# Per-step order of exp units, PV groups and projection jobs on PE and ACT, and the turned-max round trip through DRAM moved from the SP queue to the ACT queue

A Trainium2 kernel in raw Bass, reviewed for correctness before it was run.

## The reference

~~~python
import numpy as np
import jax
import jax.numpy as jnp
def _softmax(x, axis=-1):
    return jax.nn.softmax(x, axis=axis)
def _gelu(x):
    return jax.nn.gelu(x, approximate=True)
def _silu(x):
    return jax.nn.silu(x)
def _sigmoid(x):
    return jax.nn.sigmoid(x)
def _layernorm(x, axis=-1, eps=1e-05):
    m = jnp.mean(x, axis=axis, keepdims=True)
    v = jnp.var(x, axis=axis, keepdims=True)
    return (x - m) / jnp.sqrt(v + eps)
def _scatter_add(tgt, idx, src, axis=0):
    return tgt.at[idx].add(src)
def _segment_sum(src, seg, n):
    return jax.ops.segment_sum(src, seg, n)
kernel_name = 'mk_recurrent_d1_jaxref_r8_1c3831'
def setup_inputs(seed: int=0):
    np.random.seed(seed)
    _w = jnp.asarray
    def _L0_attn_setup():
        import jax, jax.numpy as jnp
        import numpy as np
        B, S, E, H, ML = (4, 128, 128, 16, 256)
        HD = E // H
        def _layernorm(x, g, b, eps=1e-05):
            m = x.mean(-1, keepdims=True)
            v = ((x - m) ** 2).mean(-1, keepdims=True)
            return (x - m) * jax.lax.rsqrt(v + eps) * g + b
        def _causal_mask(size, rel_pos):
            flipped = jnp.flip(rel_pos[:, :size], -1)
            neg_inf = jnp.full((rel_pos.shape[0], size), -jnp.inf, rel_pos.dtype)
            padded = jnp.concatenate([flipped, neg_inf], axis=-1)
            idx = jnp.arange(size)[None, :] - jnp.arange(size)[:, None] + size - 1
            return padded[:, idx]
        key = jax.random.key(seed)
        ks = jax.random.split(key, 8)
        s = 0.02
        return {'x': jax.random.normal(ks[0], (B, S, E), dtype=jnp.float32), 'rel_pos': jax.random.normal(ks[1], (H, ML), dtype=jnp.float32), 'in_proj_w': jax.random.normal(ks[2], (3 * E, E), dtype=jnp.float32) * s, 'in_proj_b': jnp.zeros((3 * E,), jnp.float32), 'out_w': jax.random.normal(ks[3], (E, E), dtype=jnp.float32) * s, 'out_b': jnp.zeros((E,), jnp.float32), 'w1': jax.random.normal(ks[4], (4 * E, E), dtype=jnp.float32) * s, 'b1': jnp.zeros((4 * E,), jnp.float32), 'w2': jax.random.normal(ks[5], (E, 4 * E), dtype=jnp.float32) * s, 'b2': jnp.zeros((E,), jnp.float32), 'ln1_g': jnp.ones((E,), jnp.float32), 'ln1_b': jnp.zeros((E,), jnp.float32), 'ln2_g': jnp.ones((E,), jnp.float32), 'ln2_b': jnp.zeros((E,), jnp.float32)}
    _L0_attn_in = _L0_attn_setup()
    def _L0_ffn_setup():
        import jax, jax.numpy as jnp
        import numpy as np
        DIM = 128
        def _reference_tuple_inner(x, W_r, W_k, W_v, mu_r, mu_k):
            B, T, C = x.shape
            x_prev = jnp.concatenate([jnp.zeros((B, 1, C), x.dtype), x[:, :-1, :]], axis=1)
            xr = mu_r * x + (1.0 - mu_r) * x_prev
            xk = mu_k * x + (1.0 - mu_k) * x_prev
            r = jax.nn.sigmoid(jnp.einsum('btc,dc->btd', xr, W_r))
            k = jnp.einsum('btc,dc->btd', xk, W_k)
            k_act = jnp.square(jax.nn.relu(k))
            out = r * jnp.einsum('btc,dc->btd', k_act, W_v)
            new_state = x[:, -1, :]
            return (out, new_state)
        key = jax.random.key(seed)
        ks = jax.random.split(key, 6)
        B, T, C = (8, 256, DIM)
        x = jax.random.normal(ks[0], (B, T, C), dtype=jnp.float32)
        s = 1.0 / np.sqrt(C)
        W_r = jax.random.uniform(ks[1], (C, C), jnp.float32, -s, s)
        W_k = jax.random.uniform(ks[2], (C, C), jnp.float32, -s, s)
        W_v = jax.random.uniform(ks[3], (C, C), jnp.float32, -s, s)
        mu_r = jax.random.uniform(ks[4], (C,), jnp.float32)
        mu_k = jax.random.uniform(ks[5], (C,), jnp.float32)
        return {'x': x, 'W_r': W_r, 'W_k': W_k, 'W_v': W_v, 'mu_r': mu_r, 'mu_k': mu_k}
    _L0_ffn_in = _L0_ffn_setup()
    _d = {'L0_attn_x': _L0_attn_in['x'], 'L0_attn_rel_pos': _L0_attn_in['rel_pos'], 'L0_attn_in_proj_w': _L0_attn_in['in_proj_w'], 'L0_attn_in_proj_b': _L0_attn_in['in_proj_b'], 'L0_attn_out_w': _L0_attn_in['out_w'], 'L0_attn_out_b': _L0_attn_in['out_b'], 'L0_attn_w1': _L0_attn_in['w1'], 'L0_attn_b1': _L0_attn_in['b1'], 'L0_attn_w2': _L0_attn_in['w2'], 'L0_attn_b2': _L0_attn_in['b2'], 'L0_attn_ln1_g': _L0_attn_in['ln1_g'], 'L0_attn_ln1_b': _L0_attn_in['ln1_b'], 'L0_attn_ln2_g': _L0_attn_in['ln2_g'], 'L0_attn_ln2_b': _L0_attn_in['ln2_b'], 'L0_ffn_W_r': _L0_ffn_in['W_r'], 'L0_ffn_W_k': _L0_ffn_in['W_k'], 'L0_ffn_W_v': _L0_ffn_in['W_v'], 'L0_ffn_mu_r': _L0_ffn_in['mu_r'], 'L0_ffn_mu_k': _L0_ffn_in['mu_k']}
    _x0 = _d['L0_attn_x']
    _d['L0_attn_x'] = jax.random.normal(jax.random.fold_in(jax.random.key(seed), 1), (32, 256, 128), dtype=_x0.dtype)
    del _x0
    return _d
def reference(L0_attn_x, L0_attn_rel_pos, L0_attn_in_proj_w, L0_attn_in_proj_b, L0_attn_out_w, L0_attn_out_b, L0_attn_w1, L0_attn_b1, L0_attn_w2, L0_attn_b2, L0_attn_ln1_g, L0_attn_ln1_b, L0_attn_ln2_g, L0_attn_ln2_b, L0_ffn_W_r, L0_ffn_W_k, L0_ffn_W_v, L0_ffn_mu_r, L0_ffn_mu_k):
    def _L0_attn_ref(x, rel_pos, in_proj_w, in_proj_b, out_w, out_b, w1, b1, w2, b2, ln1_g, ln1_b, ln2_g, ln2_b):
        import jax, jax.numpy as jnp
        import numpy as np
        B, S, E, H, ML = (4, 128, 128, 16, 256)
        HD = E // H
        def _layernorm(x, g, b, eps=1e-05):
            m = x.mean(-1, keepdims=True)
            v = ((x - m) ** 2).mean(-1, keepdims=True)
            return (x - m) * jax.lax.rsqrt(v + eps) * g + b
        def _causal_mask(size, rel_pos):
            flipped = jnp.flip(rel_pos[:, :size], -1)
            neg_inf = jnp.full((rel_pos.shape[0], size), -jnp.inf, rel_pos.dtype)
            padded = jnp.concatenate([flipped, neg_inf], axis=-1)
            idx = jnp.arange(size)[None, :] - jnp.arange(size)[:, None] + size - 1
            return padded[:, idx]
        b, s, e = x.shape
        xn = _layernorm(x, ln1_g, ln1_b)
        qkv = xn @ in_proj_w.T + in_proj_b
        q, k, v = jnp.split(qkv, 3, axis=-1)
        q = q.reshape(b, s, H, HD).transpose(0, 2, 1, 3)
        k = k.reshape(b, s, H, HD).transpose(0, 2, 1, 3)
        v = v.reshape(b, s, H, HD).transpose(0, 2, 1, 3)
        mask = _causal_mask(s, rel_pos)
        scores = jnp.einsum('bhqd,bhkd->bhqk', q, k) / np.sqrt(HD) + mask[None]
        attn = jax.nn.softmax(scores, axis=-1)
        o = jnp.einsum('bhqk,bhkd->bhqd', attn, v)
        o = o.transpose(0, 2, 1, 3).reshape(b, s, e)
        att_out = o @ out_w.T + out_b
        x = x + att_out
        xm = _layernorm(x, ln2_g, ln2_b)
        mlp = jax.nn.relu(xm @ w1.T + b1) @ w2.T + b2
        return x + mlp
    def _L0_ffn_ref(x, W_r, W_k, W_v, mu_r, mu_k):
        import jax, jax.numpy as jnp
        import numpy as np
        DIM = 128
        def _reference_tuple_inner(x, W_r, W_k, W_v, mu_r, mu_k):
            B, T, C = x.shape
            x_prev = jnp.concatenate([jnp.zeros((B, 1, C), x.dtype), x[:, :-1, :]], axis=1)
            xr = mu_r * x + (1.0 - mu_r) * x_prev
            xk = mu_k * x + (1.0 - mu_k) * x_prev
            r = jax.nn.sigmoid(jnp.einsum('btc,dc->btd', xr, W_r))
            k = jnp.einsum('btc,dc->btd', xk, W_k)
            k_act = jnp.square(jax.nn.relu(k))
            out = r * jnp.einsum('btc,dc->btd', k_act, W_v)
            new_state = x[:, -1, :]
            return (out, new_state)
        return _reference_tuple_inner(x, W_r, W_k, W_v, mu_r, mu_k)[0]
    x = L0_attn_x
    xn = _layernorm(x, axis=-1)
    s = _L0_attn_ref(xn, L0_attn_rel_pos, L0_attn_in_proj_w, L0_attn_in_proj_b, L0_attn_out_w, L0_attn_out_b, L0_attn_w1, L0_attn_b1, L0_attn_w2, L0_attn_b2, L0_attn_ln1_g, L0_attn_ln1_b, L0_attn_ln2_g, L0_attn_ln2_b)
    g = _silu(_L0_ffn_ref(xn, L0_ffn_W_r, L0_ffn_W_k, L0_ffn_W_v, L0_ffn_mu_r, L0_ffn_mu_k))
    x = x + s * g
    return x
_drawn_inputs = setup_inputs
def setup_inputs(seed=0):
    import zlib
    import numpy as np
    out = dict(_drawn_inputs(seed))
    spreads = {'L0_attn_in_proj_b': (0.0, 0.8),
     'L0_attn_out_b': (0.0, 0.8),
     'L0_attn_b1': (0.0, 0.8),
     'L0_attn_b2': (0.0, 0.8),
     'L0_attn_ln1_g': (1.0, 0.6),
     'L0_attn_ln1_b': (0.0, 0.8),
     'L0_attn_ln2_g': (1.0, 0.6),
     'L0_attn_ln2_b': (0.0, 0.8)}
    factors = {'L0_attn_rel_pos': 8.0,
     'L0_attn_in_proj_w': 8.0,
     'L0_attn_out_w': 8.0,
     'L0_attn_w1': 8.0,
     'L0_attn_w2': 8.0,
     'L0_ffn_W_r': 6.229,
     'L0_ffn_mu_r': 8.0}
    for name, (base, spread) in spreads.items():
        noise = np.random.default_rng([zlib.crc32(name.encode()), seed]).standard_normal(out[name].shape)
        drawn = base * np.exp(spread * noise) if base else spread * noise
        out[name] = jnp.asarray(drawn.astype(out[name].dtype))
    for name, factor in factors.items():
        out[name] = (out[name] * factor).astype(out[name].dtype)
    return out
~~~

## The kernel before

This version passed the check below.

Parts that the change does not touch are left out, as marked.

~~~python
from contextlib import ExitStack
import numpy as np
import concourse.bass as bass
from concourse import mybir
BATCHES, SEQ, EMB, HEADS = 32, 256, 128, 16
HEAD_DIM = EMB // HEADS
TILE = 128
TT = SEQ // TILE
HIDDEN = 4 * EMB
FT = HIDDEN // TILE
EPS = 1e-5
MASKED = -1e30
QSCALE = HEAD_DIM ** -0.5
BLOCKS = 3
STACK_DMAS = 16 * 2 * BLOCKS
PAIR_ROWS = 6 * HEAD_DIM
A_ROWS = 96
M_ROW = 96
B_ROWS = M_ROW + 2
HALF = HEADS // 2
GROUP = 4
GROUPS = HEADS // GROUP
UNITS = 3 * GROUPS
UNIT_AT = {4 * g + i: 3 * g + n for g in range(GROUPS) for n, i in enumerate((0, 1, 3))}
ADDED = ()
UNROLL = 4
C_WQKV = 0
C_WO = C_WQKV + 3 * EMB
C_W1 = C_WO + EMB
C_W2 = C_W1 + HIDDEN
C_WR = C_W2 + HIDDEN
C_WK = C_WR + EMB
C_WV = C_WK + EMB
C_ID = C_WV + EMB
C_BO = C_ID + EMB
C_B2 = C_BO + EMB
C_BQ = C_B2 + EMB
C_BK = C_BQ + 1
C_B1 = C_BK + 1
C_G1 = C_B1 + FT
C_L1 = C_G1 + 1
C_G2 = C_L1 + 1
C_L2 = C_G2 + 1
C_MR = C_L2 + 1
C_MK = C_MR + 1
C_BV = C_MK + 1
C_ALL = C_BV + 1
# ... lines 48 to 50 left out
ALU = mybir.AluOpType
ACT = mybir.ActivationFunctionType
# ... lines 53 to 55 left out
class Batch:
# ... lines 57 to 62 left out
    def index(self):
        return self.first if self.turn is None else self.turn * UNROLL + self.first
    def slot(self, n):
        return self.first % n
def count(per, b, extra):
    n = per * b.first + extra
    assert b.turn is None or n > 0, "a wait in the loop must be above zero"
    return n if b.turn is None else b.turn * (UNROLL * per) + n
def count2(per, b, extra):
    n = per * (b.first // 2) + extra
    assert b.turn is None or n > 0, "a wait in the loop must be above zero"
    return n if b.turn is None else b.turn * (UNROLL // 2 * per) + n
def wait(eng, sem, value):
    if isinstance(value, int) and value <= 0:
        return
    eng.wait_ge(sem, value)
def group_heads(grp):
    return [grp // 2 * HALF + 2 * j + grp % 2 for j in range(GROUP)]
def hold(eng, passed):
    eng.sem_inc(passed, 1)
# ... lines 83 to 92 left out
JOBS = [("xT", 0, 0), ("max1", 1, 2), ("qk", 1, 0), ("oT", 0, 3), ("v", 1, 0), ("onT", 0, 3), ("k", 1, 0),
        ("att", 0, 3), ("max0", 1, 1), ("r", 0, 0), ("y", 1, 0), ("x2T", 0, 3), ("up0", 1, 3), ("up1", 0, 3),
        ("down", 1, 3)]
BANK = {name: bank for name, bank, _ in JOBS}
def gated_block(nc, x, consts, rel_kq, rel_qk, out):
    parts_dram = nc.dram_tensor("parts_dram", (2, 2, 3, HEAD_DIM, HEADS, SEQ), BF16).ap()
    max_dram = nc.dram_tensor("max_dram", (2, 2, 2, HALF * TT * TILE), BF16).ap()
    with ExitStack() as ctx:
        def sb(name, shape, dt=F32):
            return ctx.enter_context(nc.sbuf_tensor(name, shape, dt))
        def pb(name, shape, dt=F32):
            return ctx.enter_context(nc.psum_tensor(name, shape, dt))
        def sem(name):
            return ctx.enter_context(nc.semaphore(name))
# ... lines 107 to 127 left out
        qk32 = sb("qk32", [128, 2, SEQ])
        rest = sb("rest", [128, 2, SEQ])
        parts = sb("parts", [128, 2, 2, 3, SEQ], BF16)
        vst = sb("vst", [128, 4, TT, HEADS, 32])
# ... lines 132 to 184 left out
        s_qkhi = sem("s_qkhi")
        s_rest = sem("s_rest")
        s_mid = sem("s_mid")
        s_low = sem("s_low")
        s_pout = sem("s_pout")
# ... lines 190 to 197 left out
        s_yps = sem("s_yps")
        s_y2 = sem("s_y2")
        s_thy = sem("s_thy")
        s_thq = sem("s_thq")
        s_gate = sem("s_gate")
        s_sA = sem("s_sA")
# ... lines 204 to 206 left out
        s_mps = [sem(f"s_mps{h}") for h in range(2)]
        s_mT = [sem(f"s_mT{h}") for h in range(2)]
        s_mout = [sem(f"s_mout{h}") for h in range(2)]
        s_min = [[sem(f"s_min{i}{h}") for h in range(2)] for i in range(2)]
        s_sB = sem("s_sB")
        s_add = sem("s_add")
        s_exp = sem("s_exp")
        s_pv = sem("s_pv")
        s_osb = sem("s_osb")
        s_oTps = sem("s_oTps")
        s_rsum = sem("s_rsum")
# ... lines 218 to 238 left out
        FREED = {"max1": (s_mT[1], 1, 1), "xT": (s_xT, 1, 1), "oT": (s_on, 1, 1), "qk": (s_qkhi, 1, 1),
                 "onT": (s_onT, 1, 1), "att": (s_x1, 1, 1), "v": (s_v, 1, 1), "max0": (s_mT[0], 1, 1),
                 "k": (s_krelu, 1, 1), "x2T": (s_xmT, 1, 1), "up0": (s_h, 2, 1), "up1": None,
                 "down": (s_s1, 1, 2), "r": (s_thr, 1, 1), "y": (s_y2, 1, 1)}
        def bank_free(eng, name, s):
            at = [j[0] for j in JOBS].index(name)
            back = [(j, 0) for j in JOBS[:at][::-1]] + [(j, n) for n in range(1, 4) for j in JOBS[::-1]]
            for (other, bank, lag), steps in back:
                b = s.minus(lag + steps)
                if bank == JOBS[at][1] and b.live():
                    if FREED[other]:
                        done, per, which = FREED[other]
                        wait(eng, done, count(per, b, which))
                    return
        def col(c):
# ... lines 254 to 258 left out
        def _(sp):
            xv = x.rearrange("b (t p) e -> b p t e", p=TILE)
            ov = out.rearrange("b (t p) e -> b p t e", p=TILE)
            sp.dma_start(xin[:, 0], xv[0]).then_inc(s_xin[0], 16)
            sp.dma_start(cst[:], consts).then_inc(s_cst, 16)
            sp.dma_start(relA[:], rel_qk).then_inc(s_rela, 16)
            sp.dma_start(relB[:], rel_kq).then_inc(s_relb, 16)
            def stack_half(b, h):
                p = b.slot(2)
                heads = slice(h * HALF, h * HALF + HALF)
                sp.wait_ge(s_pout, count(16, b, 16))
                hold(sp, s_passs)
                wait(sp, s_sB, count(12, b.minus(2), 6 * h + 6))
                if h == 0:
                    wait(sp, s_init, 1 if b.first < 2 and b.turn is None else 0)
                for block in range(BLOCKS):
                    n, row = BLOCKS - block, (3 * block - block * (block - 1) // 2) * HEAD_DIM
                    rows = slice(row, row + n * HEAD_DIM)
                    sp.dma_start(qst[rows, p, heads, :], parts_dram[p, 0, 0:n, :, heads, :].rearrange(
                        "c d h q -> (c d) (h q)")).then_inc(s_st[p][h], 16)
                    sp.dma_start(kst[rows, p, heads, :], parts_dram[p, 1, block:block + 1, :, heads, :].rearrange(
                        "c d h q -> c d (h q)").to_broadcast([n, HEAD_DIM, HALF * SEQ])).then_inc(s_st[p][h], 16)
            def max_half(b, h):
                p = b.slot(2)
                dst = max_dram[p, h].rearrange("c (n q) -> (c n) q", q=TILE)
                sp.wait_ge(s_mT[h], count(1, b, 1))
                sp.dma_start(dst, maxT[:, h, :]).then_inc(s_mout[h], 16)
                sp.wait_ge(s_mout[h], count(16, b, 16))
                sp.dma_start(qst[M_ROW:M_ROW + 2, p, h * HALF:(h + 1) * HALF, :],
                             max_dram[p, h].rearrange("c (h q) -> c h q", q=SEQ)).then_inc(s_min[p][h], 16)
            def step(s):
                n, f, a, b, c = stages(s)
                if n.live() and (n.first > 0 or n.turn is not None):
                    wait(sp, s_xn, count(1, n, -1))
                    hold(sp, s_passs)
                    sp.dma_start(xin[:, n.slot(2)], xv[n.index()]).then_inc(s_xin[n.slot(2)], 16)
                if b.live():
                    max_half(b, 1)
                if c.live():
                    sp.dma_start(xc[:, c.slot(2)], xv[c.index()]).then_inc(s_xc[c.slot(2)], 16)
                if f.live():
                    p = f.slot(2)
                    sp.wait_ge(s_low, count(1, f, 1))
                    hold(sp, s_passs)
                    wait(sp, s_st[p][1], count2(STACK_DMAS, f, 0))
                    sp.dma_start(parts_dram[p].rearrange("i c d h q -> (d h) (i c) q"),
                                 parts[:, p].rearrange("p i c q -> p (i c) q")).then_inc(s_pout, 16)
                    stack_half(f, 0)
                if a.live():
                    max_half(a, 0)
                if c.live():
                    sp.wait_ge(s_yo, count(1, c, 1))
                    hold(sp, s_passs)
                    sp.dma_start(ov[c.index()], yo[:, c.slot(2)]).then_inc(s_out[c.slot(2)], 16)
                if f.live():
                    stack_half(f, 1)
                if c.live():
                    sp.wait_ge(s_out[c.slot(2)], count2(16, c, 16))
                    hold(sp, s_passs)
            each_step(sp, step)
            for o in s_out:
                sp.wait_ge(o, 16 * BATCHES // 2)
        @block.gpsimd
        def _(pool):
            nc.gpsimd.memset(neghalf[:], -0.5).then_inc(s_initp, 1)
            nc.gpsimd.memset(xn0T[:, :, 0:1], 0.0).then_inc(s_initp, 1)
            def init_v():
                nc.gpsimd.memset(vst[:], 0.0).then_inc(s_initp, 1)
# ... lines 327 to 330 left out
            def step(s):
                n, f, a, b, c = stages(s)
                if c.live():
                    pool.wait_ge(s_cst, 16)
                    nc.gpsimd.tensor_tensor(xb[:], xn0[:, c.slot(4)], spread(C_BO), ALU.add).then_inc(s_xb, 1)
                if f.live():
                    p = f.slot(2)
                    pool.wait_ge(s_xT, count(1, f, 1))
                    wait(pool, s_xrk, count(1, f, 0))
                    nc.gpsimd.tensor_tensor(dx[:], xn0T[:, p, 1:SEQ + 1], xn0T[:, p, 0:SEQ],
                                            ALU.subtract).then_inc(s_dx, 1)
                    pool.wait_ge(s_qkhi, count(1, f, 1))
                    nc.gpsimd.tensor_tensor(rest[:], qk32[:], parts[:, p, :, 0], ALU.subtract).then_inc(s_rest, 1)
                    pool.wait_ge(s_mid, count(1, f, 1))
                    nc.gpsimd.tensor_tensor(parts[:, p, :, 2], rest[:], parts[:, p, :, 1],
                                            ALU.subtract).then_inc(s_low, 1)
                if f.live():
                    pool.wait_ge(s_krelu, count(1, f, 1))
                    wait(pool, s_yps, count(1, f, 0))
                    nc.gpsimd.tensor_tensor(kact[:], krelu[:], krelu[:], ALU.mult).then_inc(s_kact, 1)
                if c.live():
# ... lines 352 to 366 left out
                if n.live():
# ... lines 368 to 384 left out
                    for t in range(TT):
                        ins = nc.gpsimd.tensor_scalar(xn0[:, n.slot(4), t], xin[:, n.slot(2), t], nm[:, t:t + 1],
                                                      rs0[:, t:t + 1], ALU.add, ALU.mult)
                        ins.then_inc(s_xa, 1)
# ... lines 389 to 391 left out
                    for t in range(TT):
                        ins = nc.gpsimd.tensor_scalar(xh[:, n.slot(2), t], xn0[:, n.slot(4), t], rs1[:, t:t + 1],
                                                      1.0, ALU.mult, ALU.mult)
                    ins.then_inc(s_xn, 1)
                if s.first == -1 and s.turn is None:
                    init_v()
                if f.live():
                    pool.wait_ge(s_thy, count(1, f, 1))
                    hold(pool, s_passp)
                    nc.gpsimd.tensor_scalar(thq[:], thy[:], 0.25, 0.25, ALU.mult, ALU.add).then_inc(s_thq, 1)
                    pool.wait_ge(s_thq, count(1, f, 1))
                    nc.gpsimd.tensor_tensor(gate[:, f.slot(4)], thq[:], y2[:], ALU.mult).then_inc(s_gate, 1)
                if c.live():
                    pool.wait_ge(s_s1, count(1, c, 2))
                    nc.gpsimd.tensor_tensor(s2[:], s1[:], gate[:, c.slot(4)], ALU.mult).then_inc(s_s2, 1)
                    pool.wait_ge(s_s2, count(1, c, 1))
                    pool.wait_ge(s_xc[c.slot(2)], count2(16, c, 16))
                    nc.gpsimd.tensor_tensor(yo[:, c.slot(2)], s2[:].rearrange("p (t e) -> p t e", t=TT),
                                            xc[:, c.slot(2)], ALU.add).then_inc(s_yo, 1)
            each_step(pool, step)
        @block.scalar
        def _(act):
            def exp_unit(b, u):
                if u in ADDED:
                    act.wait_ge(s_add, count(len(ADDED), b, ADDED.index(u) + 1))
                else:
                    act.wait_ge(s_sB, count(12, b, u + 1))
                wait(act, s_pv, count(4, b, u // 3 - 1))
                nc.scalar.activation(prob[:, u % 6], psB[u % 3][:], ACT.Exp).then_inc(s_exp, 1)
            def turned_max(b, h):
                bank = psP[BANK[f"max{h}"]]
                act.wait_ge(s_mps[h], count(1, b, 1))
                wait(act, s_mout[h], count(16, b, 0))
                nc.scalar.activation(maxT[:, h, :], bank[0:2 * HALF * TT, 0:TILE // 2].bitcast(BF16),
                                     ACT.Copy).then_inc(s_mT[h], 1)
            def step(s):
                n, f, a, b, c = stages(s)
                def units(*us):
                    for u in us:
                        if b.live():
                            exp_unit(b, u)
                if s.first == 0 and s.turn is None:
                    act.wait_ge(s_cst, 16)
                    act.wait_ge(s_initp, 2)
                    act.wait_ge(s_bqs, 1)
                units(0)
                if f.live():
                    p = f.slot(2)
                    ps = psP[BANK["xT"]]
                    act.wait_ge(s_xTps, count(1, f, 1))
                    wait(act, s_xrk, count(1, f, -1))
                    wait(act, s_dx, count(1, f, -1))
                    nc.scalar.activation(xn0T[:, p, 1:SEQ + 1], ps[:, 0:SEQ], ACT.Copy)
                    nc.scalar.activation(xn1T[:, p], ps[:, SEQ:2 * SEQ], ACT.Identity, scale=col(C_G1),
                                         bias=col(C_L1)).then_inc(s_xT, 1)
                units(1)
                if b.live():
                    turned_max(b, 1)
                if c.live():
                    act.wait_ge(s_pv, count(4, c, 4))
                    nc.scalar.activation(osb[:], psO[:], ACT.Copy).then_inc(s_osb, 1)
                units(2)
                if f.live():
                    ps = psP[BANK["qk"]]
                    act.wait_ge(s_qkps, count(1, f, 1))
                    wait(act, s_rest, count(1, f, 0))
                    wait(act, s_pout, count(16, f.minus(1), 0))
                    for q_dst, k_dst in ((qk32[:, 0], qk32[:, 1]), (parts[:, p, 0, 0], parts[:, p, 1, 0])):
                        nc.scalar.activation(q_dst, ps[:, 0:SEQ], ACT.Identity, scale=QSCALE, bias=bqs[:])
                        ins = nc.scalar.activation(k_dst, ps[:, SEQ:2 * SEQ], ACT.Identity, bias=col(C_BK))
                    ins.then_inc(s_qkhi, 1)
                units(3)
                if f.live():
                    if f.first == 0 and f.turn is None:
                        act.wait_ge(s_initp, 5)
                    act.wait_ge(s_vps, count(1, f, 1))
                    dst = vst[:, f.slot(4)].rearrange("p t h w -> p (t h w)")
                    dst = bass.AP(dst.tensor, dst.offset,
                                  [list(dst.ap[0]), [64, TT * HEADS // 2], [32 + HEAD_DIM, 2], [1, HEAD_DIM]])
                    nc.scalar.activation(dst, psP[BANK["v"]][:, 0:SEQ].rearrange("p (m g w) -> p m g w", g=2, w=8),
                                         ACT.Copy).then_inc(s_v, 1)
                units(4)
                if c.live():
                    act.wait_ge(s_onTps, count(1, c, 1))
                    nc.scalar.activation(onT[:], psP[BANK["onT"]][:, 0:SEQ], ACT.Identity,
                                         bias=col(C_BV)).then_inc(s_onT, 1)
                if f.live():
                    act.wait_ge(s_rest, count(1, f, 1))
                    nc.scalar.activation(parts[:, p, :, 1], rest[:], ACT.Copy).then_inc(s_mid, 1)
                units(5)
                if f.live():
                    act.wait_ge(s_kps, count(1, f, 1))
                    wait(act, s_kact, count(1, f, 0))
                    nc.scalar.activation(krelu[:], psP[BANK["k"]][:, 0:SEQ], ACT.Relu).then_inc(s_krelu, 1)
                units(6, 7)
                if a.live():
                    turned_max(a, 0)
                if f.live():
                    act.wait_ge(s_rps, count(1, f, 1))
                    wait(act, s_y2, count(1, f, 0))
                    nc.scalar.activation(thr[:], psP[BANK["r"]][:, 0:SEQ], ACT.Tanh, scale=0.5).then_inc(s_thr, 1)
                units(8)
                if c.live():
                    act.wait_ge(s_x2Tps, count(1, c, 1))
                    nc.scalar.activation(xmT[:], psP[BANK["x2T"]][:, 0:SEQ], ACT.Identity, scale=col(C_G2),
                                         bias=col(C_L2)).then_inc(s_xmT, 1)
                if f.live():
                    act.wait_ge(s_y2, count(1, f, 1))
                    wait(act, s_thq, count(1, f, 0))
                    nc.scalar.activation(thy[:], y2[:], ACT.Tanh, scale=0.25).then_inc(s_thy, 1)
                units(9)
                for i in range(2):
                    if c.live():
                        act.wait_ge(s_upps, count(2, c, i + 1))
                        for j in range(2):
                            k = 2 * i + j
                            ins = nc.scalar.activation(hT[:, k], psP[BANK[f"up{i}"]][:, j * SEQ:(j + 1) * SEQ],
                                                       ACT.Relu, bias=col(C_B1 + k))
                        ins.then_inc(s_h, 1)
                    units(10 + i)
            each_step(act, step)
        @block.vector
        def _(dve):
            def init_stacks():
                nc.vector.memset(qst[:].bitcast(F32), 0.0).then_inc(s_initv, 1)
                nc.vector.memset(kst[:].bitcast(F32), 0.0).then_inc(s_initv, 1)
                dve.wait_ge(s_initv, 2)
                nc.vector.memset(kst[M_ROW:M_ROW + 2], 1.0).then_inc(s_init, 1)
                nc.vector.tensor_copy(identb[:], ident).then_inc(s_init, 1)
                nc.vector.tensor_copy(identr[:], ident).then_inc(s_init, 1)
            def init_rel():
                dve.wait_ge(s_relb, 16)
                nc.vector.tensor_copy(relBh[:], relB[:]).then_inc(s_relh, 1)
                dve.wait_ge(s_relh, 1)
                nc.vector.tensor_tensor(relBl[:], relB[:], relBh[:].bitcast(F32), ALU.subtract).then_inc(s_relh, 1)
            def ttr(b, h):
                bank = psA[h % 2]
                dve.wait_ge(s_sA, count(16, b, h + 1))
                hold(dve, s_passd)
                for t in range(TT):
                    s = bank[:, 0:TILE] if t == 0 else bank[:, TILE:TILE + SEQ]
                    ins = nc.vector.tensor_tensor_reduce(
                        out=s, in0=s, in1=relA[:, h, SEQ - (t + 1) * TILE:SEQ], scale=1.0, scalar=MASKED,
                        op0=ALU.add, op1=ALU.max, accum_out=mx[:, h, t:t + 1])
                ins.then_inc(s_ttr, 1)
            def add_rel(b, u):
                heads, width = unit_heads(u)
                bank = psB[u % 3][:].rearrange("p (n q) -> p n q", q=width)
# ... lines 540 to 542 left out
            def max_parts(b, h):
                m = mx[:, h * HALF:(h + 1) * HALF, :].rearrange("p h t -> p (h t)")
                dve.wait_ge(s_ttr, count(16, b, (h + 1) * HALF))
                wait(dve, s_mps[h], count(1, b, 0))
                nc.vector.tensor_scalar(mparts[:, h, 0], m, -1.0, None, ALU.mult).then_inc(s_mhi, 1)
                dve.wait_ge(s_mhi, count(2, b, h + 1))
# ... lines 549 to 556 left out
                for t in range(TT):
                    ins = nc.vector.bn_aggr(mvt[:, t], st[:, t])
                ins.then_inc(s_done, 1)
            def step(s):
                n, f, a, b, c = stages(s)
                if s.first == -1 and s.turn is None:
                    nc.vector.memset(s1[:], 0.0).then_inc(s_s1, 1)
                    dve.wait_ge(s_cst, 16)
                    nc.vector.tensor_scalar(bqs[:], col(C_BQ), QSCALE, None, ALU.mult).then_inc(s_bqs, 1)
                if s.first == 0 and s.turn is None:
                    init_stacks()
                    init_rel()
                if s.first == 1 and s.turn is None:
                    dve.wait_ge(s_rela, 16)
                def heads(*hs):
                    for h in hs:
                        if a.live():
                            ttr(a, h)
                        if b.live() and UNIT_AT.get(h) in ADDED:
                            add_rel(b, UNIT_AT[h])
                heads(0, 1, 2, 3)
                if f.live():
                    p = f.slot(2)
                    dve.wait_ge(s_dx, count(1, f, 1))
                    wait(dve, s_rps, count(1, f, 0))
                    prev = xn0T[:, p, 0:SEQ]
                    nc.vector.scalar_tensor_tensor(out=xkT[:], in0=dx[:], scalar=col(C_MK), in1=prev,
                                                   op0=ALU.mult, op1=ALU.add)
                    nc.vector.scalar_tensor_tensor(out=xrT[:], in0=dx[:], scalar=col(C_MR), in1=prev,
                                                   op0=ALU.mult, op1=ALU.add).then_inc(s_xrk, 1)
                heads(4)
                if c.live():
                    o = psP[BANK["oT"]][:].rearrange("p (m w) -> p m w", w=32)
                    sums = o[:, :, 16:32].rearrange("p m (g w) -> p m g w", g=2)[:, :, :, 0]
                    outs = o[:, :, 0:16].rearrange("p m (g w) -> p m g w", g=2)
                    dve.wait_ge(s_oTps, count(1, c, 1))
                    nc.vector.reciprocal(rsum[:].rearrange("p (m g) -> p m g", g=2), sums).then_inc(s_rsum, 1)
                    dve.wait_ge(s_rsum, count(1, c, 1))
# ... lines 595 to 602 left out
                if c.live():
                    dve.wait_ge(s_attps, count(1, c, 1))
                    dve.wait_ge(s_xb, count(1, c, 1))
                    nc.vector.tensor_tensor(x1[:], psP[BANK["att"]][:, 0:SEQ].rearrange("p (t e) -> p t e", t=TT),
                                            xb[:], ALU.add).then_inc(s_x1, 1)
                    dve.wait_ge(s_x1, count(1, c, 1))
                    layer_stats(x1, stats2, mv2, s_st2, s_mv2, count(1, c, 1))
                heads(9, 10)
                if f.live():
                    dve.wait_ge(s_yps, count(1, f, 1))
                    dve.wait_ge(s_thr, count(1, f, 1))
                    wait(dve, s_gate, count(1, f, 0))
                    nc.vector.scalar_tensor_tensor(out=y2[:], in0=thr[:], scalar=1.0, in1=psP[BANK["y"]][:, 0:SEQ],
                                                   op0=ALU.add, op1=ALU.mult).then_inc(s_y2, 1)
                if n.live():
                    dve.wait_ge(s_xin[n.slot(2)], count2(16, n, 16))
                    wait(dve, s_ln, count(7, n, 0))
                    layer_stats(xin[:, n.slot(2)], stats, mv, s_stats, s_mv, count(1, n, 1))
                heads(11, 12, 13, 14, 15)
                if a.live():
# ... lines 623 to 630 left out
        def _(pe):
            def a_unit(b, h):
                p, bank = b.slot(2), psA[h % 2]
                if h % HALF == 0:
                    pe.wait_ge(s_st[p][h // HALF], count2(STACK_DMAS, b, STACK_DMAS))
                wait(pe, s_ttr, count(16, b, h - 1))
                nc.tensor.matmul(bank[:, 0:TILE], qst[0:A_ROWS, p, h, 0:TILE], kst[0:A_ROWS, p, h, 0:TILE],
                                 start=True, stop=True)
                nc.tensor.matmul(bank[:, TILE:TILE + SEQ], qst[0:A_ROWS, p, h, TILE:SEQ], kst[0:A_ROWS, p, h, :],
                                 start=True, stop=True).then_inc(s_sA, 1)
            def b_unit(b, u):
                p, grp, i = b.slot(2), u // 3, u % 3
                bank = psB[i]
                if u % 6 == 0:
                    pe.wait_ge(s_min[p][u // 6], count2(16, b, 16))
                wait(pe, s_exp, count(12, b, u - 2))
                heads, width = unit_heads(u)
                for n, rel in enumerate((relBh, relBl) if u not in ADDED else ()):
                    nc.tensor.matmul(bank[:], identr[:], rel[:, heads[0]:heads[-1] + 1:2, 0:width],
                                     start=(n == 0), stop=False, skip_group_check=True)
                keys = slice(0, TILE) if i < 2 else slice(TILE, SEQ)
                for j, h in enumerate(heads):
                    ins = nc.tensor.matmul(bank[:, j * width:(j + 1) * width], kst[0:B_ROWS, p, h, keys],
                                           qst[0:B_ROWS, p, h, SEQ - width:SEQ],
                                           start=(j == 0 and u in ADDED),
                                           stop=(j == len(heads) - 1), skip_group_check=True)
                ins.then_inc(s_sB, 1)
            def pv(b, grp):
                if grp == 0:
                    pe.wait_ge(s_v, count(1, b, 1))
                    wait(pe, s_osb, count(1, b, 0))
                pe.wait_ge(s_exp, count(12, b, 3 * grp + 3))
                u, gg = grp // 2, grp % 2
                for kt in range(TT):
                    for j in range(GROUP):
                        w = vst[:, b.slot(4), kt, group_heads(grp)[j], :]
                        if kt == 0:
                            o = psO[32 * j:32 * j + 32, u * SEQ:(u + 1) * SEQ]
                            pr = prob[:, 3 * gg + j // 2, (j % 2) * SEQ:(j % 2 + 1) * SEQ]
                        else:
                            o = psO[32 * j:32 * j + 32, u * SEQ + TILE:(u + 1) * SEQ]
                            pr = prob[:, 3 * gg + 2, j * TILE:(j + 1) * TILE]
                        ins = nc.tensor.matmul(o, w, pr, start=(gg == 0 and kt == 0), stop=(gg == 1 and kt == 1),
                                               skip_group_check=True)
                ins.then_inc(s_pv, 1)
            def turned_max(b, h):
                bank = psP[BANK[f"max{h}"]]
                pe.wait_ge(s_mp, count(2, b, h + 1))
                nc.tensor.transpose(bank[0:2 * HALF * TT, 0:TILE // 2].bitcast(BF16),
                                    mparts[:, h].rearrange("p c n -> p (c n)"), identb[:]).then_inc(s_mps[h], 1)
            def turn(dst, src):
                return nc.tensor.transpose(dst, src, ident)
            def job(name, s, b):
                if not b.live():
                    return
                bank_free(pe, name, s)
                ps = psP[BANK[name]]
                p = b.slot(2)
                if name == "max1":
                    turned_max(b, 1)
                elif name == "max0":
                    turned_max(b, 0)
                elif name == "xT":
                    pe.wait_ge(s_xn, count(1, b, 1))
                    for t in range(TT):
                        turn(ps[:, t * TILE:(t + 1) * TILE], xn0[:, b.slot(4), t])
                    for t in range(TT):
                        ins = turn(ps[:, SEQ + t * TILE:SEQ + (t + 1) * TILE], xh[:, p, t])
                    ins.then_inc(s_xTps, 1)
                elif name == "qk":
                    pe.wait_ge(s_xT, count(1, b, 1))
                    for i in range(2):
# ... lines 703 to 720 left out
                elif name == "y":
# ... lines 722 to 725 left out
                    ins.then_inc(s_yps, 1)
                elif name == "oT":
                    pe.wait_ge(s_osb, count(1, b, 1))
                    for t in range(TT):
                        for u in range(2):
                            ins = turn(ps[:, (2 * t + u) * TILE:(2 * t + u + 1) * TILE],
                                       osb[:, u * SEQ + t * TILE:u * SEQ + (t + 1) * TILE])
                    ins.then_inc(s_oTps, 1)
                elif name == "onT":
                    pe.wait_ge(s_on, count(1, b, 1))
                    for t in range(TT):
                        ins = turn(ps[:, t * TILE:(t + 1) * TILE], on[:, t * EMB:(t + 1) * EMB])
                    ins.then_inc(s_onTps, 1)
                elif name == "att":
                    pe.wait_ge(s_onT, count(1, b, 1))
                    for t in range(TT):
                        ins = nc.tensor.matmul(ps[:, t * EMB:(t + 1) * EMB], onT[:, t * TILE:(t + 1) * TILE],
                                               cst[:, C_WO:C_WO + EMB], start=True, stop=True)
                    ins.then_inc(s_attps, 1)
# ... lines 745 to 748 left out
                    ins.then_inc(s_x2Tps, 1)
                elif name in ("up0", "up1"):
                    i = int(name[-1])
                    pe.wait_ge(s_xmT, count(1, b, 1))
                    for j in range(2):
                        k = 2 * i + j
                        ins = nc.tensor.matmul(ps[:, j * SEQ:(j + 1) * SEQ],
                                               cst[:, C_W1 + k * TILE:C_W1 + (k + 1) * TILE], xmT[:],
                                               start=True, stop=True)
                    ins.then_inc(s_upps, 1)
                elif name == "down":
                    pe.wait_ge(s_h, count(2, b, 2))
                    for t in range(TT):
                        for k in range(FT):
                            ins = nc.tensor.matmul(ps[:, t * EMB:(t + 1) * EMB], hT[:, k, t * TILE:(t + 1) * TILE],
                                                   cst[:, C_W2 + k * EMB:C_W2 + (k + 1) * EMB],
                                                   start=(k == 0), stop=(k == FT - 1))
                    ins.then_inc(s_dnps, 1)
            AT = {1: ["xT", "max1"], 3: ["qk"], 4: ["oT"], 5: ["v"], 6: ["onT"], 7: ["k"], 8: ["att"],
                  9: ["max0", "r"], 10: ["y"], 11: ["x2T"], 12: ["up0"], 13: ["up1"], 15: ["down"]}
            LAGS = {name: lag for name, _, lag in JOBS}
            def step(s):
                n, f, a, b, c = stages(s)
                if s.first == 0 and s.turn is None:
                    pe.wait_ge(s_cst, 16)
                if s.first == 1 and s.turn is None:
                    pe.wait_ge(s_init, 3)
                if s.first == 2 and s.turn is None:
                    pe.wait_ge(s_relh, 2)
                for i in range(HEADS):
                    if a.live():
                        a_unit(a, i)
                    if i % 4 == 2:
                        if i == 2:
                            if c.live():
                                pv(c, GROUPS - 1)
                        elif b.live():
                            pv(b, i // 4 - 1)
                    elif b.live():
                        b_unit(b, UNIT_AT[i])
                    for name in AT.get(i, []):
                        job(name, s, s.minus(LAGS[name]))
            each_step(pe, step)
_OUT = (BATCHES, SEQ, EMB)
def kernel(**inputs):
    import concourse.bacc as _bacc
    from concourse.bass_utils import run_bass_kernel_spmd as _run
    a = {k: np.asarray(v) for k, v in inputs.items()}
    def t(w):
        return np.ascontiguousarray(w.T)
    def row(v):
        return np.tile(v[None, :], (128, 1))
# ... lines 801 to 817 left out
    for name, v in (("x", a["L0_attn_x"]), ("consts", consts), ("rel_kq", rel_kq), ("rel_qk", rel_qk)):
        arrays[f"in_{name}"] = np.ascontiguousarray(v)
        args.append(nc.dram_tensor(f"in_{name}", v.shape, F32, kind="ExternalInput").ap())
    args.append(nc.dram_tensor("out_0", _OUT, F32, kind="ExternalOutput").ap())
# ... lines 822 to 825 left out
~~~

## The change

The change lets each engine's instruction order follow the moment its inputs are ready, so that PE and ACT stall less on each other. On PE the three score units of a group come first and the PV group follows them; on ACT the last exp unit of a batch moves to the start of the next step, and several evacuations change place among the exp units. The row-max bounce through `max_dram` is now issued by ACT, which produces `maxT`. It is split into a store right after the copy and a later load into `qst`, which frees SP from two blocking round trips per step.

~~~diff
--- before.py
+++ after.py
@@ -20,9 +20,9 @@
 HALF = HEADS // 2
 GROUP = 4
 GROUPS = HEADS // GROUP
 UNITS = 3 * GROUPS
-UNIT_AT = {4 * g + i: 3 * g + n for g in range(GROUPS) for n, i in enumerate((0, 1, 3))}
+UNIT_AT = {4 * g + i: 3 * g + n for g in range(GROUPS) for n, i in enumerate((0, 1, 2))}
 ADDED = ()
 UNROLL = 4
 C_WQKV = 0
 C_WO = C_WQKV + 3 * EMB
@@ -277,24 +277,14 @@
                     sp.dma_start(qst[rows, p, heads, :], parts_dram[p, 0, 0:n, :, heads, :].rearrange(
                         "c d h q -> (c d) (h q)")).then_inc(s_st[p][h], 16)
                     sp.dma_start(kst[rows, p, heads, :], parts_dram[p, 1, block:block + 1, :, heads, :].rearrange(
                         "c d h q -> c d (h q)").to_broadcast([n, HEAD_DIM, HALF * SEQ])).then_inc(s_st[p][h], 16)
-            def max_half(b, h):
-                p = b.slot(2)
-                dst = max_dram[p, h].rearrange("c (n q) -> (c n) q", q=TILE)
-                sp.wait_ge(s_mT[h], count(1, b, 1))
-                sp.dma_start(dst, maxT[:, h, :]).then_inc(s_mout[h], 16)
-                sp.wait_ge(s_mout[h], count(16, b, 16))
-                sp.dma_start(qst[M_ROW:M_ROW + 2, p, h * HALF:(h + 1) * HALF, :],
-                             max_dram[p, h].rearrange("c (h q) -> c h q", q=SEQ)).then_inc(s_min[p][h], 16)
             def step(s):
                 n, f, a, b, c = stages(s)
                 if n.live() and (n.first > 0 or n.turn is not None):
                     wait(sp, s_xn, count(1, n, -1))
                     hold(sp, s_passs)
                     sp.dma_start(xin[:, n.slot(2)], xv[n.index()]).then_inc(s_xin[n.slot(2)], 16)
-                if b.live():
-                    max_half(b, 1)
                 if c.live():
                     sp.dma_start(xc[:, c.slot(2)], xv[c.index()]).then_inc(s_xc[c.slot(2)], 16)
                 if f.live():
                     p = f.slot(2)
@@ -303,10 +293,8 @@
                     wait(sp, s_st[p][1], count2(STACK_DMAS, f, 0))
                     sp.dma_start(parts_dram[p].rearrange("i c d h q -> (d h) (i c) q"),
                                  parts[:, p].rearrange("p i c q -> p (i c) q")).then_inc(s_pout, 16)
                     stack_half(f, 0)
-                if a.live():
-                    max_half(a, 0)
                 if c.live():
                     sp.wait_ge(s_yo, count(1, c, 1))
                     hold(sp, s_passs)
                     sp.dma_start(ov[c.index()], yo[:, c.slot(2)]).then_inc(s_out[c.slot(2)], 16)
@@ -420,11 +408,18 @@
                 nc.scalar.activation(prob[:, u % 6], psB[u % 3][:], ACT.Exp).then_inc(s_exp, 1)
             def turned_max(b, h):
                 bank = psP[BANK[f"max{h}"]]
                 act.wait_ge(s_mps[h], count(1, b, 1))
-                wait(act, s_mout[h], count(16, b, 0))
                 nc.scalar.activation(maxT[:, h, :], bank[0:2 * HALF * TT, 0:TILE // 2].bitcast(BF16),
                                      ACT.Copy).then_inc(s_mT[h], 1)
+                act.wait_ge(s_mT[h], count(1, b, 1))
+                act.dma_start(max_dram[b.slot(2), h].rearrange("c (n q) -> (c n) q", q=TILE),
+                              maxT[:, h, :]).then_inc(s_mout[h], 16)
+            def max_rows(b, h):
+                p = b.slot(2)
+                act.wait_ge(s_mout[h], count(16, b, 16))
+                act.dma_start(qst[M_ROW:M_ROW + 2, p, h * HALF:(h + 1) * HALF, :],
+                              max_dram[p, h].rearrange("c (h q) -> c h q", q=SEQ)).then_inc(s_min[p][h], 16)
             def step(s):
                 n, f, a, b, c = stages(s)
                 def units(*us):
                     for u in us:
@@ -433,9 +428,10 @@
                 if s.first == 0 and s.turn is None:
                     act.wait_ge(s_cst, 16)
                     act.wait_ge(s_initp, 2)
                     act.wait_ge(s_bqs, 1)
-                units(0)
+                if c.live():
+                    exp_unit(c, UNITS - 1)
                 if f.live():
                     p = f.slot(2)
                     ps = psP[BANK["xT"]]
                     act.wait_ge(s_xTps, count(1, f, 1))
@@ -443,15 +439,12 @@
                     wait(act, s_dx, count(1, f, -1))
                     nc.scalar.activation(xn0T[:, p, 1:SEQ + 1], ps[:, 0:SEQ], ACT.Copy)
                     nc.scalar.activation(xn1T[:, p], ps[:, SEQ:2 * SEQ], ACT.Identity, scale=col(C_G1),
                                          bias=col(C_L1)).then_inc(s_xT, 1)
-                units(1)
+                units(0)
                 if b.live():
                     turned_max(b, 1)
-                if c.live():
-                    act.wait_ge(s_pv, count(4, c, 4))
-                    nc.scalar.activation(osb[:], psO[:], ACT.Copy).then_inc(s_osb, 1)
-                units(2)
+                units(1)
                 if f.live():
                     ps = psP[BANK["qk"]]
                     act.wait_ge(s_qkps, count(1, f, 1))
                     wait(act, s_rest, count(1, f, 0))
@@ -459,9 +452,14 @@
                     for q_dst, k_dst in ((qk32[:, 0], qk32[:, 1]), (parts[:, p, 0, 0], parts[:, p, 1, 0])):
                         nc.scalar.activation(q_dst, ps[:, 0:SEQ], ACT.Identity, scale=QSCALE, bias=bqs[:])
                         ins = nc.scalar.activation(k_dst, ps[:, SEQ:2 * SEQ], ACT.Identity, bias=col(C_BK))
                     ins.then_inc(s_qkhi, 1)
-                units(3)
+                if b.live():
+                    max_rows(b, 1)
+                if c.live():
+                    act.wait_ge(s_pv, count(4, c, 4))
+                    nc.scalar.activation(osb[:], psO[:], ACT.Copy).then_inc(s_osb, 1)
+                units(2)
                 if f.live():
                     if f.first == 0 and f.turn is None:
                         act.wait_ge(s_initp, 5)
                     act.wait_ge(s_vps, count(1, f, 1))
@@ -469,47 +467,52 @@
                     dst = bass.AP(dst.tensor, dst.offset,
                                   [list(dst.ap[0]), [64, TT * HEADS // 2], [32 + HEAD_DIM, 2], [1, HEAD_DIM]])
                     nc.scalar.activation(dst, psP[BANK["v"]][:, 0:SEQ].rearrange("p (m g w) -> p m g w", g=2, w=8),
                                          ACT.Copy).then_inc(s_v, 1)
+                units(3)
+                if f.live():
+                    act.wait_ge(s_rest, count(1, f, 1))
+                    nc.scalar.activation(parts[:, p, :, 1], rest[:], ACT.Copy).then_inc(s_mid, 1)
                 units(4)
                 if c.live():
                     act.wait_ge(s_onTps, count(1, c, 1))
                     nc.scalar.activation(onT[:], psP[BANK["onT"]][:, 0:SEQ], ACT.Identity,
                                          bias=col(C_BV)).then_inc(s_onT, 1)
                 if f.live():
-                    act.wait_ge(s_rest, count(1, f, 1))
-                    nc.scalar.activation(parts[:, p, :, 1], rest[:], ACT.Copy).then_inc(s_mid, 1)
-                units(5)
-                if f.live():
                     act.wait_ge(s_kps, count(1, f, 1))
                     wait(act, s_kact, count(1, f, 0))
                     nc.scalar.activation(krelu[:], psP[BANK["k"]][:, 0:SEQ], ACT.Relu).then_inc(s_krelu, 1)
-                units(6, 7)
+                units(5)
                 if a.live():
                     turned_max(a, 0)
                 if f.live():
                     act.wait_ge(s_rps, count(1, f, 1))
                     wait(act, s_y2, count(1, f, 0))
                     nc.scalar.activation(thr[:], psP[BANK["r"]][:, 0:SEQ], ACT.Tanh, scale=0.5).then_inc(s_thr, 1)
-                units(8)
+                units(6, 7)
                 if c.live():
                     act.wait_ge(s_x2Tps, count(1, c, 1))
                     nc.scalar.activation(xmT[:], psP[BANK["x2T"]][:, 0:SEQ], ACT.Identity, scale=col(C_G2),
                                          bias=col(C_L2)).then_inc(s_xmT, 1)
-                if f.live():
-                    act.wait_ge(s_y2, count(1, f, 1))
-                    wait(act, s_thq, count(1, f, 0))
-                    nc.scalar.activation(thy[:], y2[:], ACT.Tanh, scale=0.25).then_inc(s_thy, 1)
-                units(9)
-                for i in range(2):
+                if a.live():
+                    max_rows(a, 0)
+                units(8)
+                def hidden(i):
                     if c.live():
                         act.wait_ge(s_upps, count(2, c, i + 1))
                         for j in range(2):
                             k = 2 * i + j
                             ins = nc.scalar.activation(hT[:, k], psP[BANK[f"up{i}"]][:, j * SEQ:(j + 1) * SEQ],
                                                        ACT.Relu, bias=col(C_B1 + k))
                         ins.then_inc(s_h, 1)
-                    units(10 + i)
+                hidden(0)
+                if f.live():
+                    act.wait_ge(s_y2, count(1, f, 1))
+                    wait(act, s_thq, count(1, f, 0))
+                    nc.scalar.activation(thy[:], y2[:], ACT.Tanh, scale=0.25).then_inc(s_thy, 1)
+                units(9)
+                hidden(1)
+                units(10)
             each_step(act, step)
         @block.vector
         def _(dve):
             def init_stacks():
@@ -571,10 +574,10 @@
                 def heads(*hs):
                     for h in hs:
                         if a.live():
                             ttr(a, h)
-                        if b.live() and UNIT_AT.get(h) in ADDED:
-                            add_rel(b, UNIT_AT[h])
+                        if b.live() and UNIT_AT.get(h - 1) in ADDED:
+                            add_rel(b, UNIT_AT[h - 1])
                 heads(0, 1, 2, 3)
                 if f.live():
                     p = f.slot(2)
                     dve.wait_ge(s_dx, count(1, f, 1))
@@ -763,9 +766,9 @@
                             ins = nc.tensor.matmul(ps[:, t * EMB:(t + 1) * EMB], hT[:, k, t * TILE:(t + 1) * TILE],
                                                    cst[:, C_W2 + k * EMB:C_W2 + (k + 1) * EMB],
                                                    start=(k == 0), stop=(k == FT - 1))
                     ins.then_inc(s_dnps, 1)
-            AT = {1: ["xT", "max1"], 3: ["qk"], 4: ["oT"], 5: ["v"], 6: ["onT"], 7: ["k"], 8: ["att"],
+            AT = {1: ["xT", "max1"], 3: ["qk"], 5: ["oT", "v"], 7: ["onT", "k"], 8: ["att"],
                   9: ["max0", "r"], 10: ["y"], 11: ["x2T"], 12: ["up0"], 13: ["up1"], 15: ["down"]}
             LAGS = {name: lag for name, _, lag in JOBS}
             def step(s):
                 n, f, a, b, c = stages(s)
@@ -777,10 +780,10 @@
                     pe.wait_ge(s_relh, 2)
                 for i in range(HEADS):
                     if a.live():
                         a_unit(a, i)
-                    if i % 4 == 2:
-                        if i == 2:
+                    if i % 4 == 3:
+                        if i == 3:
                             if c.live():
                                 pv(c, GROUPS - 1)
                         elif b.live():
                             pv(b, i // 4 - 1)
~~~

## The check

The check is the build for the chip, then a run in the instruction-level simulator with its race detector on. The run must end, and the outputs must be finite and agree with the reference within bounds. The ways it can end:

A. it passes
B. a data race: two accesses to the same memory (SBUF, PSUM or DRAM) that nothing orders, a PSUM bank conflict among them
C. a semaphore race: a wait that different increments can meet, or an increment or clear that is not ordered with a wait and can change what the wait sees
D. deadlock or hang: instructions wait on each other for ever, whether the build finds the cycle, the simulator stops, or the run times out
E. NaN or inf turns up in an output or on the way
F. wrong values: finite, but they differ from the reference by more than the check allows
G. a read of memory that was never written or still holds another tile's data, or an access out of bounds
H. the build refuses the kernel: no space, an operand or instruction that the hardware rules do not allow, or a check of the builder such as low-precision accumulation
I. the chip stops the program with an error

## The review, before the run

From `JOBS`, step s works on f=s, a=s-1, b=s-2, c=s-3.

**Deadlock on the new PE and ACT orders (riskiest).** PE per step, by slot:
- 0–3: b0; b1, xT, max1; b2; pv(c,3), qk.
- 4–7: b3; b4, oT, v; b5; pv(b,0), onT, k.
- 8–11: b6, att; b7, max0, r; b8, y; pv(b,1), x2T.
- 12–15: b9, up0; b10, up1; b11; pv(b,2), down.

ACT per step: e11(c), xT, e0, max1, e1, qk, rows1, osb, e2, v, e3, mid, e4, onT, krelu, e5, max0, thr, e6, e7, xmT, rows0, e8, hidden0, thy, e9, hidden1, e10.

- `wait(pe, s_exp, count(12, b, u - 2))`: b2 needs 12b, which is e11 of c, first in ACT's step. That exp needs only b11 and pv(c,1) of the previous step.
- pv(c,3) needs 12c+12, the same exp. b0 and b1 need e9 and e10 of the previous step.
- oT at slot 5 needs osb, which now follows qk and rows1; qk comes from slot 3 and rows1 from max1 at slot 1.
- pv(b,0) needs e2 and osb(c). b6 needs e3 and rows1. b7 needs e4. b8 and pv(b,1) need e5.
- b9 needs e6. b11 and pv(b,2) need e8, behind xmT (slot 11) and rows0 (max0, slot 9).
- DVE waits for `s_oTps` after `heads(4)`. PE reaches oT after a5, which needs `s_ttr` 16a+4, heads 0–3 only. No cycle.
- Pool's `low` needs `mid`, which needs `rest` and thus qk. `down` needs hidden1, behind thy, which needs y from slot 10.

**Counts.** `units` covers 0–10 while b is live and `exp_unit(c, UNITS - 1)` adds the twelfth one step later, before e0 of the next batch. `s_exp` still rises 12 per batch in unit order. c is live one step beyond b, so batch 31 gets its last exp. New counts in the loop are positive wherever the old `pv(c, …)` counts were.

**prob, psB, psO.** e11 waits for `s_pv` 4c+2, so pv(c,1) has left slot 5. e3 waits for 4b, so pv(c,3) has left slot 3. e0 waits for 4b-1, pv(c,2). pv(b,0) waits for `s_osb` = b before it restarts psO.

**maxT.** The dropped `wait(act, s_mout[h], count(16, b, 0))` is covered: `max_rows` waits for 16b+16 on the same engine before the next `turned_max` of that half. The store follows `act.wait_ge(s_mT[h], count(1, b, 1))`, so the copy has finished.

**max_dram.** The load waits for `s_mout`. The next store to that slot is two batches later. PE has waited for `s_min` of the old load by then, and ACT has waited for `s_sB` behind it.

**qst rows 96–97.** The readers are the b units of two batches ago. ACT has seen their `s_sB`. The a units read rows 0–95 and stack DMAs write rows 0–47. SP used to have `s_init` in front of these writes. Now the memset reaches ACT through `dve.wait_ge(s_initv, 2)`, `s_init`, PE's `pe.wait_ge(s_init, 3)` and `s_mps`.

**Semaphores.** `s_mout[h]` has one DMA outstanding at a time. `s_min[p][h]` rises again only after PE's wait on the previous value, seen through `s_sB`.

**SP without max_half.** The `xin`, parts and stack DMAs keep their own waits, and the `xc` load still rests on SP's earlier `s_yo` waits. Reuse of `parts_dram` is ordered by `s_st[p][1]` and, for half 0, by `s_low` ← `s_mid` ← e0(b) ← PE's a units.

**PSUM banks.** The `AT` order still equals the `JOBS` order, so `bank_free` names the true predecessor. `up1` with `None` is covered by `down` waiting for `s_h`.

**Build and numerics.** `UNIT_AT` keys match the `i % 4 != 3` branch, and `ADDED` is empty, so the DVE edit is inert. The Trainium skill's DMA page allows plain DMAs from SP and ACT. The arithmetic is unchanged.

Least trust: the ACT-issued load into `qst`, whose write-after-read order now rests on the exp units' waits for `s_sB` and whose initialisation order is only transitive.

A 88%, B 4%, C 2%, D 3%, E 0.5%, F 1%, G 0.5%, H 0.8%, I 0.2%.
Forecast: A.

## The result

The version passed the check.

## Which parts matter

Each of these was run through the same check:

- the change without its part at lines 493 to 511 (from `units(8)`) of the kernel before: deadlocked ("DeadlockException: Deadlock detected! / simulate(): machine quiescent with 25 timeline(s) still parked — deadlock: /   core 0 I-1002: parked on SemWait { wait: SyncWait { sync_type: semaphore, id: 118, ant_name: Some("s_xTps"), wait_mode: sem_ge_imm, wait_value: Some(3), wait_reg: None }, receive_overhead_ns: 4 }")

## Why

The version passed with the race detector on. One run with a part left out also exists, and it bears on the riskiest place.

**ACT's load of the row maxima must come before what waits for it.** With the stage lags of `JOBS`, step s handles f=s, a=s-1, b=s-2, c=s-3. ACT calls `max_rows(a, 0)` one step before PE's b0 of that batch. PE's b0 waits at `pe.wait_ge(s_min[p][u // 6], count2(16, b, 16))`.

The part left out in the run contains the call `max_rows(a, 0)`, while SP's `max_half` was still removed. In the printed code nothing then raises `s_min[p][0]`.

Count it at step 2, where f is batch 2 and b is batch 0. In PE's code order, b0 stands in slot 0 and needs 16 on `s_min[0][0]`. Job `xT` for batch 2 comes after it, in slot 1, and makes the third `s_xTps` increment. In ACT's code order, `act.wait_ge(s_xTps, count(1, f, 1))` asks for 3, ahead of that step's exp units.

PE therefore stops at b0, and ACT waits for PE. The tool message, a parked wait on `s_xTps` with value 3, agrees. PE's own wait is not printed, so it is inferred by this count.

The same mixture would also skip e6 and e7 and run e11 twice per batch. The hang comes before those can matter, so the run does not test them.

**Half 1.** `max_rows(b, 1)` stands after qk and before `units(2)`. PE's b6 needs `s_min[p][1]`, and e6 stands later on ACT. A call placed behind `units(6, 7)` would leave e6 waiting for b6 and b6 waiting for a load behind e6 (not run).

**Store, then load, through `max_dram`.** `act.wait_ge(s_mT[h], count(1, b, 1))` orders the copy before the store. `act.wait_ge(s_mout[h], count(16, b, 16))` orders the store before the load. The Trainium skill's DMA page says that two DMAs on one queue are not ordered by it, so the second wait is needed. It also replaces the deleted wait before `maxT` is overwritten. Without it the load could take old data (not run).

**Overwriting `qst` rows 96–97.** Half 0 of a batch is loaded one step after the b units of the batch two before it ran. ACT's exp units of that earlier step waited for their `s_sB`. Half 1 is loaded two steps after its earlier readers, and e11 stands between. The first write follows the memset through `s_init`, `pe.wait_ge(s_init, 3)` and `s_mps`.

**Exp count.** `units` runs 0–10, and `exp_unit(c, UNITS - 1)` runs the twelfth at the start of the next step, before e0 of the next batch. `s_exp` thus stays at 12 per batch in unit order, as PE's waits assume. That exp needs b11 and pv(c,1), both from the step before. PE's b2 and pv(c,3) need it in the same step, and ACT issues it first.

**PE jobs.** `AT` moves oT and onT but keeps the order of `JOBS`, from which `bank_free` finds the previous user of a bank. Swapping two jobs of one bank in `AT` alone would make it wait for the wrong release (not run).

The evidence does not settle whether the other parts are needed, nor whether the new order is faster. `stages` and `each_step` are left out; the lags rest on `JOBS` and agree with the value 3.

## On a chip

The pass comes from the simulator, and no run on a chip is shown. The DMA page supports the wait for the full 16 between ACT's store and load, but how long ACT stands at that wait on a chip, and whether the move saves time, rests on nothing shown.

## The review in hindsight

The forecast of A was right. The deciding step was listing PE's and ACT's orders slot by slot and setting each wait against them, including "b6 needs e3 and rows1" and the exp that b2 and pv(c,3) share.

The run with a part left out hangs on a relation the list treats thinly. It names rows0 before b11 and pv(b,2), where rows0 merely delays e8. It does not say outright that rows0 of one step releases b0 of the next through `s_min[p][0]`. That omission is small, since the order is right in the full change.

The place of least trust, the order of the load into `qst`, was traced to `s_sB` and `s_init` and drew no report.

## What to carry to other kernels

When a DMA moves from one engine's queue to another, find every wait on its semaphore and check that the new issue point stands ahead of all work on that engine which depends on the waiter, in the same trip and in the next. Here, by the count above, leaving out the part with the load for one half stopped PE at the first unit that needed it, and the printed message named a different semaphore. When a reported wait has a value, work out the trip from it and look upstream in the producer's code order for what stopped it. A store followed by a load of the same bytes needs proof in between that the store is complete, such as its full completion count, even on one queue.
